# A change to a kernel

A Trainium2 kernel in raw Bass. Each change is traced through the code before it is run; then its result is given, and at the end why.

## The inputs

From the reference program:

~~~python
kernel_name = 'mk_gnn_preln_d4_gnn_r32_c96c5f'
~~~

The reference program's inputs, by name, type and shape:

~~~text
x: float32 [3125, 64]
src: int32 [100000]
dst: int32 [100000]
edge_type_200: int32 [100000]
edge_weight: float32 [100000]
L0_gnn_emb_rel: float32 [200, 64]
L0_gnn_loop_weight: float32 [64, 64]
L0_gnn_attn_w1: float32 [192, 64]
L0_gnn_attn_w2: float32 [64, 1]
L1_gnn_W_msg: float32 [64, 64]
L1_gnn_b_msg: float32 [64]
L1_gnn_W_upd: float32 [128, 64]
L1_gnn_b_upd: float32 [64]
L3_gnn_W_att: float32 [64, 512]
L3_gnn_att_src: float32 [8, 64]
L3_gnn_att_dst: float32 [8, 64]
L3_gnn_bias_att: float32 [64]
L3_gnn_W1: float32 [64, 128]
L3_gnn_b1: float32 [128]
L3_gnn_W2: float32 [128, 64]
L3_gnn_b2: float32 [64]
L3_gnn_ln1_g: float32 [64]
L3_gnn_ln1_b: float32 [64]
L3_gnn_ln2_g: float32 [64]
L3_gnn_ln2_b: float32 [64]
~~~

## The kernel

This version passes the check below. Parts that the changes do not touch are left out, as marked.

~~~python
from contextlib import ExitStack
import concourse.bass as bass
from concourse import mybir
ALU = mybir.AluOpType
ACT = mybir.ActivationFunctionType
AX_X = mybir.AxisListType.X
F32 = mybir.dt.float32
BF16 = mybir.dt.bfloat16
I32 = mybir.dt.int32
U8 = mybir.dt.uint8
P = 128
RING = 16
HALF = RING // 2
BIG = 1.0e38
LN_EPS = 1e-5
SM_EPS = 1e-16
def free(ap, dims, offset=0):
    return bass.AP(ap.tensor, ap.offset + offset, [list(ap.ap[0]), *[list(d) for d in dims]])
# ... lines 19 to 26 left out
):
    N, D = x.shape
    E = src.shape[0]
    RELS = emb_rel.shape[0]
    H = att_src.shape[0]
    NP = 125
    NB = N // NP
    assert NB * NP == N and D == 64
    C = -(-E // (P * RING)) * RING
    EP = P * C
# ... lines 37 to 39 left out
    TILES = -(-E // P)
    KP = -(-C // P) * P
    WN = 3
    WB = -(-NP // WN)
    NW = NB * WB
# ... lines 45 to 59 left out
    HD = H * D
    BANK = 512
    PERB = 4
    TW16 = 16
    NW16 = -(-N // TW16)
    K16 = -(-(TILES + NW16 - 1) // 8) * 8
    G16 = -(-K16 // P)
    CH = 8
    NCH = -(-TILES // CH)
    LT = NCH * CH
    SLOTS = 30
    assert LT == C and TW16 * H == P
    assert CH * (SLOTS - 2) - 1 >= NW16 + K16 - (TILES + NW16 - 1) + CH
    WIDE = 3 * N
    LOW = WIDE + 1
    LC = 512
    LG = 7
    LCHUNKS = EP // LC
# ... lines 78 to 80 left out
    assert LGROUPS * LG * LC == EP and MIX <= P
    def rows16(g):
        return min(P, K16 - g * P)
    ctx = ExitStack()
    with ctx:
        def sb(name, shape, dt=F32):
            return ctx.enter_context(nc.sbuf_tensor(name, shape, dt))
        def sem(name):
            return ctx.enter_context(nc.semaphore(name))
        def dram(name, shape, dt=F32):
            return nc.dram_tensor(name, shape, dt).ap()
        d_code = dram("d_code", (4, EP), U8)
        d_score = dram("d_score", (LCHUNKS, LC))
        d_dense = dram("d_dense", (EP, 3))
        d_pos = dram("d_pos", (OG, P), I32)
        d_blk = dram("d_blk", (NB, P, 2 * N))
        d_h3 = dram("d_h3", (N, D))
        d_stash = dram("d_stash", (NCH, P, CH * D))
        d_dst = dram("d_dst", (EP, 1))
        d_start = dram("d_start", (N, 1))
        d_wsum = dram("d_wsum", (EP, 1))
        d_tab = dram("d_tab", (3 * G16, P), I32)
        d_sum3 = dram("d_sum3", (EP, H))
# ... lines 104 to 110 stand in the diff
        ones = sb("ones", [P, P])
        ones_bf = ones.bitcast(BF16)
        tri = sb("tri", [NP, NP])
        iota_all = sb("iota_row", [P, max(KP, K16)])
# ... lines 115 to 117 left out
        zero_bf = sb("zero_bf", [P, BANK], BF16)
# ... lines 119 to 140 left out
        arena = sb("arena", [P, SLOTS * CH * D])
# ... lines 142 to 149 left out
        HT = arena[0:D, NB * D:NB * D + N].rearrange("p (b n) -> p b n", b=NB)
        at = NB * D + N
        look_t = arena[:, at:at + 4 * P].bitcast(BF16).rearrange("p (s m) -> p s m", s=2)
        CODES = 3 * LG * LC // 4
        at = 2 * CODES
# ... lines 155 to 162 left out
        big = sb("big", [P, NB * HD])
# ... lines 164 to 170 left out
        notst = over(P, C + 8)
        negst = over(P, C + 8)
        cf_sum = sb("cf_sum", [2 * H, P])
        cf_max = sb("cf_max", [2 * H, P])
        cb_sum = sb("cb_sum", [H, P])
        cb_max = sb("cb_max", [H, P])
# ... lines 177 to 192 left out
        qa = sb("qa", [P, K16 * H])
# ... lines 194 to 209 left out
        at = 12 * C
# ... lines 211 to 228 left out
        at = W + (W + 7 * CW + 1) // 2
# ... lines 230 to 252 left out
        TW = WG * P + 8
        rank_in = big[0:NP, 9 * TW:9 * TW + NW]
# ... lines 255 to 279 left out
        at = C * NB // 2
# ... lines 281 to 300 left out
        acc = big[:, 0:NB * HD]
        LAST_BASE = NB * HD - CH * D
        assert LAST_BASE + BANK == NB * HD and NW16 * D <= NB * HD
        base_at = vr_b[0:1, 0:K16 // CH].bitcast(I32)
        slot_at = gone[0:1, 0:K16].bitcast(I32)
        win_at = iota_all[0:1, 0:K16].bitcast(I32)
        marks = s_ring.rearrange("p (b s) m -> p b s m", b=2)
        eq_all = sb("eq16", [P, 2 * CH * TW16])
        eq16 = eq_all.rearrange("p (b s m) -> p b s m", b=2, s=CH)
        r16_f = eq_all[0:1, 0:NW16]
        TABS = 3 * G16
        need_at = bm_b[0:1, 0:K16 // CH].bitcast(I32)
        tab_c = eq_all[0:TABS, 0:P].bitcast(I32)
        tab_f = sb("tab_f", [P, TABS])
        SUMS = 4
        PG = 16
        W3 = H * C
        C2 = C // 2
        look_end = NB * D + N + 4 * P
        fa_half = [arena[:, look_end:look_end + C2 * H], arena[:, 0:C2 * H]]
        M_AT = HI_AT + C * NB // 4
        first_m, first_neg = qa[:, M_AT:M_AT + C], qa[:, M_AT + C:M_AT + 2 * C]
        last_m, last_neg = s_flat[:, 0:C], junk[:, 0:C]
        hT_post = qa[0:D, 0:NW16 * TW16]
        rep_at = NW16 * TW16
        REP = PG * TW16 * H
        self_rep = [qa[0:D, rep_at + j * REP:rep_at + (j + 1) * REP] for j in range(2)]
        assert W3 <= M_AT and M_AT + 2 * C <= qa.shape[1] and rep_at + 2 * REP <= qa.shape[1] and look_end + C2 * H <= AT0
        assert C2 * H <= NB * D + N and C <= RING * P
        NPG = -(-NW16 // PG)
        assert AT0 + 2 * PG * P <= SLOTS * CH * D
# ... lines 332 to 334 left out
        start_i = sb("start_i", [NP, NB], I32)
        last_i = sb("last_i", [NP, NB], I32)
        nfl = sb("nfl", [NP, 4, NB])
# ... lines 338 to 343 stand in the diff
        names = """consts preinc pads edges_in weights_in x_in vecs_in zero_ready fills_zero wtr wtr_sb vproj
            h_ready ht_psum ht_sb node_mm asd_sb codes_ready codes_out cnt_ready
            rows_in rows_tr rows_sb hist_s hist_used tri_in tri_done idx_ready
# ... lines 347 to 353 stand in the diff
            look_mm look_used look_sum blk_used ct_tr ct_sb ct_used
            rows_in_src srcf_ready lin_tr lin_sb dst_out start_out r16_in r16_tr k16_ready k16_tr k16_sb tab16_out
            rows16_in rows16_ready rows16_tr rows16_sb tabs_in h3_out stash_got0 stash_got1 stash_out0 stash_out1 chunk_ok
            places_ready chunk_in0 chunk_in1 chunk_in2 chunk_in3 acc_zero marks_ready step_mm step_added
            post_tr post_sb0 post_sb1 post_mm post_out
            code_in0 code_in1 lk_ready lk_hot lk_mm lk_prod lk_acc score_sb score_out score_in""".split()
        S = {n: sem(n) for n in names}
        def bank(j, parts, cols, at=0):
            return PS[0:parts, j * BANK + at:j * BANK + at + cols]
        def agg_psum():
            return free(PS[0:NP, 0:1], [[D, NB], [1, D]])
        def packed(t, w):
            return free(t[0:NP, 0, 0:1], [[w, NB], [1, w]])
        def col(buf, j, w):
            return free(buf[:, 0:1], [[w, C]], j)
# ... lines 369 to 371 left out
        al_rows = arena[:, SLOTS * CH * D - G16 * P * H:]
        PREFILL = (SLOTS * CH * D - G16 * P * H) // (CH * D)
        def al_cols(u):
            h, half = u // 2, u % 2
            first = half * PERB * P
            n = min(PERB * P, K16 - first)
            return free(qa[:, 0:1], [[H, n]], first * H + h), n
        def stash_turns(i):
            return i // 2 + 1
# ... lines 381 to 387 stand in the diff
        OV_BANK = 6
        block = ctx.enter_context(nc.Block())
        @block.sync
        def _(sp):
# ... lines 392 to 419 left out
            for j, v in enumerate((b_msg, b_upd, bias_att, b2, ln1_g, ln1_b, ln2_g, ln2_b)):
                sp.dma_start(vec[:, j, :], rows_on_all(v, P)).then_inc(S["vecs_in"], 16)
            sp.wait_ge(S["codes_ready"], 1)
            for j, t in enumerate(code_out):
                sp.dma_start(d_code[j].rearrange("(p c) -> p c", p=P), t).then_inc(S["codes_out"], 16)
            sp.dma_start(d_dense.rearrange("(p c) k -> p (c k)", p=P), big[:, 9 * C:12 * C]).then_inc(S["dense_out"], 16)
            sp.dma_start(d_dst.rearrange("(p c) k -> p (c k)", p=P), junk[:, 0:C]).then_inc(S["dst_out"], 16)
            sp.wait_ge(S["scan_ready"], 1)
            sp.dma_start(d_wsum.rearrange("(p c) k -> p (c k)", p=P), w_sum).then_inc(S["codes_out"], 16)
            def stash():
                for i in range(NCH):
                    h = i % 2
                    if i == FILL_AT + 2:
                        sp.wait_ge(S["fill_out"], 16 * NB * 2)
                        for j in range(2):
                            sp.dma_start(fa_half[j], d_fa3.rearrange("(p c) k -> p (c k)", p=P)[:, j * C2 * H:(j + 1) * C2 * H]).then_inc(S["fill_in"], 16)
# ... lines 436 to 442 stand in the diff
            sp.wait_ge(S["fill_out"], 16 * NB)
            sp.wait_ge(S["codes_out"], 16 * 5)
            sp.dma_start(fa0, d_fa0.rearrange("(p c) k -> p (c k)", p=P)).then_inc(S["fill_in"], 16)
            sp.wait_ge(S["alpha_ready"], 1)
            sp.dma_start(d_al0.rearrange("(p c) k -> p (c k)", p=P), qa[:, 0:C]).then_inc(S["alpha_out"], 16)
# ... lines 448 to 450 left out
            for b in range(BB):
                sp.dma_start(wide_in[:, b, :], d_blk[b, :, 0:N]).then_inc(S[f"blk_in{b}"], 16)
            with sp.Fori(0, (NB - 1) // BB - 1) as i:
                for b in range(BB):
                    sp.wait_ge(S["blk_used"], BB * i + (b + 1))
                    sp.dma_start(wide_in[:, b, :], d_blk[bass.ds(BB * i + (b + BB), 1), :, 0:N].rearrange("o p m -> p (o m)")).then_inc(S[f"blk_in{b}"], 16)
            sp.wait_ge(S["blk_used"], NB - BB)
            sp.dma_start(wide_in[:, 0, :], d_blk[NB - 1, :, 0:N]).then_inc(S["blk_in0"], 16)
            sp.wait_ge(S["blk_used"], NB)
            sp.wait_ge(S["ct_used"], 7 * (NB + 1))
            for t in range(2 * GROUPS * 3):
# ... lines 462 to 466 left out
                sp.dma_start(w_tile(j)[:, 0:nd, :], d_blk[PERB * g:PERB * g + nd, :, N + first * NP:N + first * NP + n].rearrange("b p m -> p b m")).then_inc(S[f"tile_in{j}"], 16)
            for j, v in enumerate((att_src, att_dst)):
# ... lines 469 to 472 left out
            sp.dma_start(d_h3.rearrange("(b p) f -> p b f", p=NP), Hn[:]).then_inc(S["h3_out"], 16)
            sp.wait_ge(S["ht_sb"], 3)
            sp.dma_start(d_hT, HT.rearrange("p b n -> p (b n)")).then_inc(S["ht_out"], 16)
# ... lines 476 to 485 stand in the diff
                if g >= 2:
                    sp.wait_ge(S["post_mul"], g - 1)
                n = (min(NW16, PG * (g + 1)) - PG * g) * TW16 * H
                sp.dma_start(self_rep[g % 2][:, 0:n], bass.AP(d_self.tensor, d_self.offset + g * REP, [[0, D], [1, n]])).then_inc(S[f"rep_in{g % 2}"], 16)
# ... lines 490 to 493 left out
        def _(pool):
# ... lines 495 to 501 left out
            nc.gpsimd.memset(zero_bf[:], 0.0)
            nc.gpsimd.memset(ones[:], 1.0)
            nc.gpsimd.memset(ident[:], 0.0)
# ... lines 505 to 507 left out
            nc.gpsimd.affine_select(out=ident[:], in_=ident[:], compare_op=ALU.not_equal, fill=1.0,
# ... lines 509 to 528 left out
            def tiles(table, first, end):
                for i in range(first, end):
                    h = i % 2
                    if i >= 2:
                        pool.wait_ge(S[f"stash_out{h}"], 16 * (stash_turns(i) - 1))
                    for s in range(CH):
                        pool.indirect_dma_start(ring[:, HALF * h + s, :], None, table,
                                                bass.IndirectOffsetOnAxis(ap=idx_lin[:, CH * i + s:CH * i + s + 1], axis=0)).then_inc(S[f"stash_got{h}"], 16)
            def node_rows(table, into, at):
                for b in range(NB):
                    pool.indirect_dma_start(into[:, b, :], None, table,
                                            bass.IndirectOffsetOnAxis(ap=at[:, b:b + 1], axis=0),
                                            bounds_check=EP - 1, oob_is_err=False).then_inc(S["nodes_in"], 16)
            def to_starts(table, vals, done):
                for b in range(NB):
                    pool.indirect_dma_start(table, bass.IndirectOffsetOnAxis(ap=start_i[:, b:b + 1], axis=0),
# ... lines 545 to 551 stand in the diff
            pool.wait_ge(S["k5_ready"], 1)
            pool.wait_ge(S["dense_out"], 16)
            for g in range(DG):
                pool.indirect_dma_start(drow[:, g * 3 * P:(g + 1) * 3 * P], None, d_dense,
                                        bass.IndirectOffsetOnAxis(ap=tk5_i[:, g:g + 1], axis=0)).then_inc(S["drows_in"], 16)
# ... lines 557 to 562 left out
            node_rows(d_wsum, free(norm[:, 0:1], [[1, NB], [1, 1]]), last_i)
# ... lines 564 to 569 left out
                pool.indirect_dma_start(dst16[0:n, g * P:(g + 1) * P], None, dst_rows,
                                        bass.IndirectOffsetOnAxis(ap=tk16_i[0:n, g:g + 1], axis=0)).then_inc(S["rows16_in"], 16)
            pool.wait_ge(S["h3_out"], 16)
            pool.wait_ge(S["lin_sb"], 1)
# ... lines 574 to 580 stand in the diff
            pool.wait_ge(S["alpha_out"], 16 * 2)
            alpha_rows = d_al3.rearrange("(t e) k -> t (e k)", e=P)
            for g in range(G16):
# ... lines 584 to 593 stand in the diff
                act.wait_ge(S["ln_var"], turn + 1)
                nc.scalar.activation(st[:, 2, :], st[:, 1, :], ACT.Sqrt).then_inc(S["ln_root"], 1)
            def turned(turn):
                act.wait_ge(S["ht_psum"], turn + 1)
# ... lines 598 to 603 left out
            def reload(c, need):
# ... lines 605 to 609 left out
                act.dma_start(arena[:, c % SLOTS * CH * D:(c % SLOTS + 1) * CH * D], d_stash[c]).then_inc(S[f"chunk_in{c % 4}"], 16)
# ... lines 611 to 615 left out
            act.dma_start(free(r16_f, [[1, NW16], [1, 1]]), bass.AP(d_start.tensor, d_start.offset, [[0, 1], [TW16, NW16], [1, 1]]), allow_slow_non_contiguous=True).then_inc(S["r16_in"], 16)
# ... lines 617 to 619 left out
            for g in range(LGROUPS):
                buf, done = codes[g % 2], S[f"code_in{g % 2}"]
                if g >= 2:
                    act.wait_ge(S["lk_prod"], LG * (g - 1))
                for j, q, first, n in ((0, 0, 0, NP), (1, 1, 0, TH), (2, 2, 0, 3 * NB), (3, 2, 3 * NB, 6)):
                    act.dma_start(buf[first:first + n, q, :], bass.AP(d_code.tensor, d_code.offset + j * EP + g * LG * LC, [[0, n], [1, LG * LC]])).then_inc(done, 16)
            act.wait_ge(S["lk_acc"], LCHUNKS)
            for g in range(2):
                n = min(P, LCHUNKS - P * g)
                nc.scalar.activation(score_sb[0:n, g, :], bank(5 + g, n, LC), ACT.Copy).then_inc(S["score_sb"], 1)
            act.wait_ge(S["score_sb"], 2)
# ... lines 631 to 637 stand in the diff
                act.wait_ge(S["drows_tr"], u + 1)
                n = min(PERB, 3 * DG - PERB * u) * P
                nc.scalar.activation(dcols[:, u * BANK:u * BANK + n], bank(u % 8, P, n), ACT.Copy).then_inc(S["drows_sb"], 1)
            act.wait_ge(S["kpos_sb"], 1)
# ... lines 642 to 644 left out
            act.wait_ge(S["exp_in"], 1)
            nc.scalar.activation(qa[:, 0:C], qa[:, 0:C], ACT.Exp).then_inc(S["exp_done"], 1)
            def part_out(i, c, u, p):
# ... lines 648 to 654 left out
                for q in range(3):
                    last = nc.scalar.activation(free(blk[:, 0:1], [[NP, NB], [WN, n], [1, WN]], q * N + p * QB * WN),
                                                free(PS[:, 0:1], [[1, NB], [BANK // 2, n], [NB, WN]], half * 3 * BANK + q * CW), ACT.Copy)
                if n < QB:
                    last = nc.scalar.activation(free(blk[:, 0:1], [[N, 3], [NP, NB], [1, WN - 1]], NP - WN + 1),
                                                free(PS[:, 0:1], [[CW, 3], [1, NB], [NB, WN - 1]], half * 3 * BANK + (QB - 1) * (BANK // 2) + NB), ACT.Copy)
                last.then_inc(S["share_sb"], 1)
            def store(i, c, u):
# ... lines 663 to 665 left out
                to = d_blk[b] if i is None else d_blk[bass.ds(2 * i + b, 1)].rearrange("o p m -> p (o m)")
                act.dma_start(to, wides[u][:, 0:2 * N]).then_inc(S[f"blk_out{u}"], 16)
            def agg_rows(i, n):
                act.wait_ge(S["agg_done"], n + 3 if i is None else 2 * i + (n + 3))
                to = agg_sb[:, n + 1, :] if i is None else agg_sb[:, bass.ds(2 * i + (n + 1), 1), :].rearrange("p a f -> p (a f)")
                nc.scalar.activation(to, bank(7, NP, D), ACT.Copy).then_inc(S["agg_out"], 1)
# ... lines 672 to 719 left out
            for u in range(G16 // PERB):
                n = min(PERB * P, K16 - PERB * P * u)
                last = nc.scalar.activation(dst16[:, u * BANK:u * BANK + n], bank(u, P, n), ACT.Copy)
# ... lines 723 to 730 left out
            act.wait_ge(S["look_sum"], LOOK_GROUPS + 1)
            act.wait_ge(S["tab16_out"], 16)
            act.dma_start(slot_at, d_tab[0:G16, :].rearrange("(o g) p -> o (g p)", o=1)[:, 0:K16]).then_inc(S["tabs_in"], 16)
# ... lines 734 to 749 stand in the diff
            for j in range(W3 // BANK, NB * HD // BANK):
                last = nc.scalar.activation(acc[:, j * BANK:(j + 1) * BANK], zero_bf[:], ACT.Copy)
            last.then_inc(S["acc_zero"], 1)
            act.wait_ge(S["ht_out"], 16)
            for c in range(PREFILL):
                reload(c, 0)
            for u in range(AL_UNITS):
                act.wait_ge(S["rows_tr"], u + 1)
                to, n = al_cols(u)
                nc.scalar.activation(to, bank(u % 8, P, n), ACT.Copy).then_inc(S["rows_sb"], 1)
            for c in range(PREFILL - 4, PREFILL):
                act.wait_ge(S[f"chunk_in{c % 4}"], chunk_count(c))
            for c in range(PREFILL):
                act.sem_inc(S["chunk_ok"], 1)
            for c in range(PREFILL, NCH):
# ... lines 765 to 770 stand in the diff
            n = N - PG * TW16 * (NPG - 1)
            act.wait_ge(S["post_mm"], NPG)
            nc.scalar.activation(free(HT[:, 0, 0:1], [[1, n]], PG * TW16 * (NPG - 1)), bank(4 + (NPG - 1) % 2, D, n), ACT.Copy).then_inc(S["post_out"], 1)
# ... lines 774 to 776 left out
            for j in range(-(-N // 500)):
                n = min(500, N - 500 * j)
# ... lines 779 to 782 left out
        def _(pe):
            def turn_nodes(turn):
                pe.wait_ge(S["h_ready"], turn + 1)
                for b in range(NB):
                    last = nc.tensor.transpose(bank(b // PERB, D, NP, (b % PERB) * P), Hn[:, b, :], ident[0:NP, 0:NP])
                last.then_inc(S["ht_psum"], 1)
                pe.wait_ge(S["ht_sb"], turn + 1)
            def zero_banks(first, n, parts=NP):
                for j in range(first, first + n):
                    nc.tensor.matmul(bank(j, parts, BANK), zero_bf[:, 0:parts], zero_bf[:], start=True, stop=True)
            pe.wait_ge(S["consts"], 1)
            pe.wait_ge(S["srcf_ready"], 1)
            for g in range(LT // P + 1):
                n = min(P, LT - g * P)
                tr = nc.tensor.transpose(bank(6 + g // PERB, P, n, g % PERB * P), srow_f[0:n, g * P:(g + 1) * P], ident[0:n, 0:n])
            tr.then_inc(S["lin_tr"], 1)
            pe.wait_ge(S["cnt_ready"], 1)
            nc.tensor.transpose(bank(4, 2 * H, P), chain_in[:, 0:2 * H], ident[:])
            nc.tensor.transpose(bank(4, H, P, P), chain_in[:, 2 * H:3 * H], ident[:]).then_inc(S["chain_tr"], 1)
            chains = [0]
            def chain(w, back=0):
                n = chains[0]
                pe.wait_ge(S["ends_ready"], n + 1)
                nc.tensor.transpose(bank(5, w, P), ends[:, 0:w], ident[:]).then_inc(S["ends_tr"], 1)
                pe.wait_ge(S["carry_in"], n + 1)
                nc.tensor.transpose(bank(6, P, w), carry_row[0:w, back:back + P], ident[0:w, 0:w]).then_inc(S["carry_tr"], 1)
# ... lines 809 to 815 left out
            nc.tensor.transpose(bank(5, D, D), wm[:], ident[0:D, 0:D]).then_inc(S["wtr"], 1)
# ... lines 817 to 841 left out
            pe.wait_ge(S["rank_in"], 1)
            for j in range(3):
                mm = nc.tensor.matmul(bank(j, P, NW // 3), ones[0:NP, :], rank_in[:, j * (NW // 3):(j + 1) * (NW // 3)], start=True, stop=True)
            mm.then_inc(S["r5_tr"], 1)
# ... lines 846 to 860 left out
            pe.wait_ge(S["k5_ready"], 1)
            for j in range(LCHUNKS):
# ... lines 863 to 865 left out
                if j == TABLES_AT:
                    pe.wait_ge(S["r16_in"], 16)
                    nc.tensor.matmul(bank(7, P, NW16), ones[0:1, :], r16_f, start=True, stop=True).then_inc(S["r16_tr"], 1)
                    pe.wait_ge(S["k16_ready"], 1)
                    nc.tensor.transpose(bank(4, TABS, P), tab_f[:], ident[:]).then_inc(S["k16_tr"], 1)
            look_sum_up(LCHUNKS - 1)
            pe.wait_ge(S["drows_in"], 16 * DG)
            pe.wait_ge(S["k5_ready"], 2)
            pe.wait_ge(S["score_sb"], 2)
            for u in range(D_UNITS):
                if u >= 8:
                    pe.wait_ge(S["drows_sb"], u - 7)
# ... lines 878 to 880 left out
                last.then_inc(S["drows_tr"], 1)
            pe.wait_ge(S["drows_sb"], D_UNITS)
            nc.tensor.transpose(bank(7, OG, P), k5[:, 5, WG:DG], ident[:]).then_inc(S["kpos_tr"], 1)
# ... lines 884 to 886 left out
            for g in range(DG):
                tr = nc.tensor.transpose(bank(g // PERB, P, P, g % PERB * P), arow[:, g * P:(g + 1) * P], ident[:])
            tr.then_inc(S["arows_tr"], 1)
# ... lines 890 to 945 left out
            def count_block(n, slot_no, i):
# ... lines 947 to 954 left out
                for g in range(7):
                    pe.wait_ge(S["ct_sb"], 7 * n + (g + 1))
                    for hi in range(PERB * g, min(PERB * g + PERB, NB)):
                        tr = nc.tensor.transpose(bank(4 + g % 4, NP, NP, (hi % PERB) * P),
                                                 blk_in[:, slot_no, hi * NP:(hi + 1) * NP], ident[0:NP, 0:NP])
                    tr.then_inc(S["ct_tr"], 1)
                    if g >= 2:
                        product(g - 2)
                nc.tensor.matmul(bank(7, 2, 2, 508), zero_bf[:, 0:2], zero_bf[:, 0:2], start=True, stop=True).then_inc(S["blk_used"], 1)
# ... lines 964 to 969 left out
            def turn_group(turn, g):
                pe.wait_ge(S["neigh_sb"], turn * GROUPS + g + 1)
                for b in range(PERB * g, min(PERB * g + PERB, NB)):
                    tr = nc.tensor.transpose(bank(0, NP, D, b * D), HT[:, b, :], ident[0:D, 0:D])
# ... lines 974 to 994 left out
            for g in range(G16):
                n = rows16(g)
                tr = nc.tensor.transpose(bank(g // PERB, P, n, g % PERB * P), dst16[0:n, g * P:(g + 1) * P], ident[0:n, 0:n])
            tr.then_inc(S["rows16_tr"], 1)
# ... lines 999 to 1006 left out
            def look_up(j, g):
                pe.wait_ge(S["look_t"], g + (1 + 2))
                pe.wait_ge(S["look_used"], g + 1)
                for s in range(CB):
                    for r in range(3):
                        mm = nc.tensor.matmul(bank(2 * j, P, HN, s * (BANK // 2)), look_t[0:NP, j, s * P:(s + 1) * P],
# ... lines 1013 to 1016 left out
                for j in range(2):
                    turn_hots(1 - j, 2 * i + (j + 1))
                    look_up(j, 2 * i + j)
# ... lines 1020 to 1026 stand in the diff
                if u >= 8:
                    pe.wait_ge(S["rows_sb"], u - 7)
                for g in range(u % 2 * PERB, min(u % 2 * PERB + PERB, G16)):
                    n = rows16(g)
                    tr = nc.tensor.transpose(bank(u % 8, P, n, g % PERB * P),
                                             free(al_rows[0:n, 0:1], [[H, P]], g * P * H + u // 2), ident[0:n, 0:n])
                tr.then_inc(S["rows_tr"], 1)
            pe.wait_ge(S["rows_sb"], AL_UNITS)
            pe.wait_ge(S["places_ready"], 1)
            for j in range(K16 // CH):
                pe.wait_ge(S["marks_ready"], j + 1)
                need = pe.value_load(need_at[:, j:j + 1], min_val=1, max_val=NCH)
                at = nc.values_load_multi_w_load_instructions(
                    slot_at[:, j * CH:(j + 1) * CH], engines=[mybir.EngineType.PE], min_val=0, max_val=(SLOTS * CH - 1) * D,
                    skip_runtime_bounds_check_because="a step's slot is a tile's number modulo the slots")[1]
                place = nc.values_load_multi_w_load_instructions(
                    win_at[:, j * CH:(j + 1) * CH], engines=[mybir.EngineType.PE], min_val=0, max_val=(CH - 1) * D,
                    skip_runtime_bounds_check_because="a window is at most one behind the window of the step before it")[1]
                if j >= SUMS:
                    pe.wait_ge(S["step_added"], j - SUMS + 1)
# ... lines 1047 to 1058 stand in the diff
                        tr = nc.tensor.transpose(bank(w % PG // PERB, D, P, w % PERB * P), acc[:, w * D:(w + 1) * D], ident[:])
                    tr.then_inc(S["post_tr"], 1)
                if g:
                    n = (min(NW16, PG * g) - PG * (g - 1)) * TW16
# ... lines 1063 to 1065 left out
                    for h in range(H):
                        mm = nc.tensor.matmul(bank(4 + (g - 1) % 2, D, n), watt[:, h * D:(h + 1) * D],
                                              free(arena[0:D, 0:1], [[P, n // TW16], [1, TW16]], AT0 + (g - 1) % 2 * PG * P + h * TW16),
# ... lines 1069 to 1071 left out
            for b in range(NB):
                tr = nc.tensor.transpose(bank(0, NP, D, b * D), HT[:, b, :], ident[0:D, 0:D])
            tr.then_inc(S["neigh_tr"], 1)
            turn_nodes(3)
            for j in range(-(-N // 500)):
                n = min(500, N - 500 * j)
# ... lines 1078 to 1084 left out
        def _(v):
            v_ = nc.vector
            done = [0]
            def go(ins, wait=True):
                done[0] += 1
                ins.then_inc(S["dve"], 1)
                if wait:
                    v.wait_ge(S["dve"], done[0])
            def mark(name):
                v.wait_ge(S["dve"], done[0])
                v.sem_inc(S[name], 1)
# ... lines 1096 to 1119 left out
            MAXOP, SUMOP, FILLOP = (ALU.add, ALU.max), (ALU.mult, ALU.add), (ALU.mult, ALU.max)
# ... lines 1121 to 1263 left out
            v.wait_ge(S["r5_tr"], 1)
            v.wait_ge(S["dense_out"], 16)
# ... lines 1266 to 1360 left out
            for j in range(LCHUNKS + 1):
                if j == TABLES_AT + 1:
                    window_tables()
                if j < LCHUNKS:
                    buf, o = codes[j // LG % 2], j % LG * LC
# ... lines 1366 to 1369 left out
                    v_.tensor_scalar(lk[0:TH, 1, j % 2, :], buf[0:TH, 1, o:o + LC], part_f[0:TH, 0:1], None, ALU.is_equal).then_inc(S["lk_hot"], 1)
                if j:
                    buf, o = codes[(j - 1) // LG % 2], (j - 1) % LG * LC
# ... lines 1373 to 1377 left out
            v.wait_ge(S["drows_in"], 16 * DG)
# ... lines 1379 to 1383 left out
            v.wait_ge(S["kpos_tr"], 1)
            go(v_.tensor_copy(pos_c[:], bank(7, OG, P)))
            mark("kpos_sb")
            def softmax0():
# ... lines 1388 to 1394 left out
                scan_one(q, b1, negst, cf_max, MAXOP, -BIG)
                scan_one(b1, b2, negst, cb_max, MAXOP, -BIG, 1)
                go(v_.tensor_tensor(q, q, b2, ALU.subtract))
                mark("exp_in")
                v.wait_ge(S["exp_done"], 1)
                scan_one(q, b1, notst, cf_sum, SUMOP, 0.0)
                scan_one(b1, b2, notst, cb_sum, FILLOP, 0.0, 1)
                go(v_.reciprocal(b0, b2))
                go(v_.tensor_tensor(q, q, b0, ALU.mult))
                mark("alpha_ready")
            def masks():
                for m, flags, back in ((first_m, notst[:, 0:C], 0), (last_m, notst[:, 1:C + 1], 1)):
                    go(v_.memset(m, 0.0))
                    at = heads(m, 0, 1, back)
                    go(v_.tensor_tensor_scan(at, heads(flags, 0, 1, back), at, 1.0, *FILLOP))
                go(v_.tensor_scalar(first_neg, first_m, 1.0, BIG, ALU.subtract, ALU.mult))
                go(v_.tensor_scalar(last_neg, last_m, 1.0, BIG, ALU.subtract, ALU.mult))
            def heads(t, j, w, back):
                if back:
                    return bass.AP(t.tensor, t.offset + j + (C - 1) * w, [list(t.ap[0]), [-w, C]])
                return free(t[:, 0:1], [[w, C]], j)
            def row_carry(buf, cf, ops, neutral, back, meanwhile=None):
                v.wait_ge(S["dve"], done[0])
                go(v_.tensor_copy(ends[:, 0:H], free(buf[:, 0:1], [[1, H]], 0 if back else (C - 1) * H)))
# ... lines 1419 to 1423 left out
                rim = P if back else 0
                go(v_.memset(carry_row[0:H, rim:rim + 1], neutral))
                def turned(t, first=0):
                    return bass.AP(t.tensor, t.offset + first + P - 1, [list(t.ap[0]), [-1, P]]) if back else t[:, first:first + P]
                go(v_.tensor_tensor_scan(turned(carry_row[0:H, :], 1 - back), turned(cf[0:H, :]), turned(bank(5, H, P)), neutral, *ops))
                mark("carry_in")
# ... lines 1430 to 1445 stand in the diff
                        go(v_.tensor_tensor_scan(free(sm[:, 0:1], [[H, C2]], h * C2 * H + j), notst[:, h * C2:(h + 1) * C2], free(fa_half[h][:, 0:1], [[H, C2]], j),
                                                 sm[:, (C2 - 1) * H + j:(C2 - 1) * H + j + 1] if h else 0.0, *SUMOP), False)
                    v.wait_ge(S["dve"], done[0])
# ... lines 1449 to 1476 stand in the diff
                    part = wa_tab[:, (2 * r + first) * DP:(2 * r + first + 1) * DP]
                    go(v_.tensor_copy(part, whole))
                    if r < 2:
                        go(v_.tensor_tensor(left, whole, part, ALU.subtract))
                    whole = left
            v.wait_ge(S["drows_sb"], D_UNITS)
            go(v_.tensor_copy(key_tab[:, 0:DP], d_lo))
            go(v_.tensor_scalar(key_tab[:, DP:2 * DP], d_c, -1.0, float(NP + 1), ALU.max, ALU.min))
# ... lines 1485 to 1502 left out
            def overflow(i, b, u):
# ... lines 1504 to 1506 left out
                with v.Fori(o0, o1) as k:
# ... lines 1508 to 1518 left out
                    for q in range(3):
                        to = blk[:, q, bass.ds(place, WN), :]
# ... lines 1521 to 1557 left out
            v.wait_ge(S["nodes_in"], 16 * NB)
# ... lines 1559 to 1581 left out
            go(v_.tensor_scalar(Hn[:], Hn[:], 0.0, None, ALU.max))
            mark("h_ready")
            v.wait_ge(S["node_mm"], 3)
            go(v_.tensor_copy(asd[:], bank(7, NP, 2 * H * NB).rearrange("p (b k) -> p b k", b=NB)))
# ... lines 1586 to 1592 stand in the diff
            go(v_.tensor_copy(src_left.rearrange("p (h g) -> p h g", h=H), free(asd[:, 0, 0:1], [[1, H], [2 * H, NB]])))
            for r in range(3):
                part = src_parts[:, r * HN:(r + 1) * HN]
                go(v_.tensor_copy(part, src_left))
                if r < 2:
                    go(v_.tensor_tensor(src_left, src_left, part, ALU.subtract))
# ... lines 1599 to 1604 left out
            def pick(j, g):
                v.wait_ge(S["look_mm"], g + (1 + 2))
                v.wait_ge(S["look_sum"], g + 1)
                v_.tensor_tensor(picked.rearrange("p (s h k) -> p s h k", s=CB, h=H),
                                 free(PS[:, 0:1], [[BANK // 2, CB], [NB, H], [1, NB]], 2 * j * BANK),
                                 hi_look[:, bass.ds(CB * g, CB), :, :], ALU.mult).then_inc(S["look_used"], 1)
            def sum_up(g):
                v.wait_ge(S["look_used"], g + (1 + 2))
                v_.tensor_reduce(qa[:, bass.ds(CB * H * g, CB * H)], picked.rearrange("p (s k) -> p s k", k=NB),
# ... lines 1614 to 1628 left out
            v.wait_ge(S["tabs_in"], 48)
            v.wait_ge(S["acc_zero"], 1)
            def step_marks(j):
# ... lines 1632 to 1634 left out
                go(v_.tensor_tensor(eq, free(iota_bf[:, 0:1], [[0, CH], [1, TW16]]),
                                    free(dst16[:, 0:1], [[1, CH], [0, TW16]], j * CH), ALU.is_equal))
                go(v_.tensor_tensor(marks[:, j % 2].rearrange("p s (h d) -> p s h d", h=H),
                                    free(eq_all[:, 0:1], [[TW16, CH], [0, H], [1, TW16]], j % 2 * CH * TW16),
                                    free(qa[:, 0:1], [[H, CH], [1, H], [0, TW16]], j * CH * H), ALU.mult))
                mark("marks_ready")
            go(v_.tensor_scalar(base_at, free(win_at, [[CH, K16 // CH]]), float(LAST_BASE), None, ALU.min))
            go(v_.tensor_tensor(win_at.rearrange("p (j s) -> p j s", s=CH), win_at.rearrange("p (j s) -> p j s", s=CH),
                                free(base_at, [[1, K16 // CH], [0, CH]]), ALU.subtract))
            mark("places_ready")
            step_marks(0)
# ... lines 1646 to 1658 stand in the diff
                if g == 0:
                    v.wait_ge(S["hT_in"], 16)
                if g >= 2:
                    v.wait_ge(S["post_mm"], g - 1)
                go(v_.tensor_tensor(sums_t.rearrange("p (w h t) -> p w h t", w=nw, h=H),
                                    free(self_rep[g % 2][:, 0:1], [[TW16 * H, nw], [1, H], [H, TW16]]),
                                    free(hT_post[:, 0:1], [[TW16, nw], [0, H], [1, TW16]], PG * TW16 * g), ALU.mult))
                mark("post_mul")
                v.wait_ge(S["post_tr"], g + 1)
                go(v_.tensor_tensor(sums_t, sums_t, PS[0:D, 0:nw * P], ALU.add))
# ... lines 1669 to 1703 left out
~~~

## The check

Each version is built for the chip and then run in the instruction-level simulator with its race detector on. The run must end, and the outputs must be finite and agree with the reference within bounds. A version can fail by a data race, a semaphore race, a deadlock, NaN or inf, wrong values, a read of memory that it has not written, or a refusal by the build. The simulator fills memory that was never written with NaN and refuses most reads of bytes that still belong to an earlier tile.

## Change 1, to the kernel above

~~~diff
--- before.py
+++ after.py
@@ -104,7 +104,8 @@
         d_self = dram("d_self", (NW16 * TW16, H))
         d_hT = dram("d_hT", (D, N))
         d_fa0 = dram("d_fa0", (EP, 1))
-        d_fa3, d_fb3 = dram("d_fa3", (EP, H)), dram("d_fb3", (EP, H))
+        d_fa3, d_max3 = dram("d_fa3", (EP, H)), dram("d_max3", (EP, H))
+        d_esc = dram("d_esc", (NW16 * TW16, H))
         d_al0, d_al3 = dram("d_al0", (EP, 1)), dram("d_al3", (EP, H))
         PS = ctx.enter_context(nc.psum_tensor("PS", [P, 8 * BANK], F32))
         ident = sb("ident", [P, P])
@@ -338,6 +339,11 @@
         asd = sb("asd", [NP, NB, 2 * H])
         nmx = sb("nmx", [NP, NB, H])
         nself = sb("nself", [NP, NB, H])
+        nsum = sb("nsum", [NP, NB, H])
+        WH = NW16 // 2
+        esc_w = asd[0:WH, :, :].rearrange("p b k -> p (b k)")[:, 0:2 * P]
+        esc = eq_all[:, 0:NW16]
+        assert 2 * WH == NW16 and 2 * P <= NB * 2 * H and NW16 <= 2 * CH * TW16
         ends = sb("ends", [P, 2 * H])
         carry_row = sb("carry_row", [2 * H, P + 1])
         carry = sb("carry", [P, 2 * H])
@@ -347,7 +353,7 @@
             ends_ready ends_tr carry_in carry_tr chain_tr scan_ready scan_out
             nodes_in fill_out fill_in alpha_ready alpha_out tab_ready dve
             ln_var ln_root x_done out_done watt_in wasd_ready ff1 ff1_sb exp_in
-            exp_done nmx_ready own_out self_in self_out ht_out hT_in rep_in0 rep_in1 post_mul dense_out rank_in r5_tr k5_ready drows_in drows_tr drows_sb kpos_tr kpos_sb
+            exp_done nmx_ready max_out self_out esc_tr ht_out hT_in rep_in0 rep_in1 post_mul dense_out rank_in r5_tr k5_ready drows_in drows_tr drows_sb kpos_tr kpos_sb
             pos_out pos_in dense_ready hot_ready one_ready part_done share_sb blk_out0 blk_out1 agg_done agg_out arows_in arows_tr
             blk_ready ov_hot ov_ready ov_mm ov_used r5_row r5_col
             blk_in0 blk_in1 blk_in2 tile_in0 tile_in1 tile_in2 tile_used neigh_sb neigh_tr look_hot look_tr look_t
@@ -381,7 +387,9 @@
         def chunk_count(c):
             return 16 * (c // 4 + 1)
         assert NCH % 2 == 0
-        FILL_AT, LOOK_AT, ROWS_AT = 24, 40, 58
+        FILL_AT, LOOK_AT, ROWS_AT, NODES_AT = 24, 40, 50, 84
+        EXP_AT, NODE_STEP = 92, K16 // CH - 7
+        assert EXP_AT - 2 < NODE_STEP
         def of_part(i, c, m=1):
             return m * c if i is None else 2 * PARTS * m * i + m * c
         assert QB * BANK // 2 <= 3 * BANK and 3 * CW <= BANK // 2
@@ -436,7 +444,7 @@
                     sp.wait_ge(S[f"stash_got{h}"], CH * 16 * stash_turns(i))
                     sp.dma_start(d_stash[i], ring[:, HALF * h:HALF * (h + 1), :].rearrange("p s f -> p (s f)")).then_inc(S[f"stash_out{h}"], 16)
             sp.wait_ge(S["zero_ready"], 1)
-            for d in (d_fa0, d_fa3, d_fb3):
+            for d in (d_fa0, d_fa3):
                 flat = d.rearrange("e k -> (e k)")
                 for j in range(d.shape[1]):
                     sp.dma_start(flat[j * EP:(j + 1) * EP].rearrange("(p c) -> p c", p=P), zrow[:]).then_inc(S["fills_zero"], 16)
@@ -476,10 +484,9 @@
             pad = zero_bf[0:NW16 * TW16 - N, 0:2 * H].bitcast(F32)
             sp.dma_start(d_self[N:NW16 * TW16, :], pad).then_inc(S["self_out"], 16)
             sp.wait_ge(S["ht_out"], 16)
+            sp.dma_start(d_esc[N:NW16 * TW16, :], pad).then_inc(S["self_out"], 16)
             stash()
-            sp.wait_ge(S["nodes_in"], 16 * NB * 2)
-            sp.dma_start(d_self[0:N, :].rearrange("(b p) k -> p b k", p=NP), packed(nmx, H)).then_inc(S["self_out"], 16)
-            sp.wait_ge(S["self_out"], 32)
+            sp.wait_ge(S["self_out"], 64)
             sp.wait_ge(S["marks_ready"], K16 // CH)
             sp.dma_start(hT_post[:, 0:N], d_hT).then_inc(S["hT_in"], 16)
             for g in range(NPG):
@@ -545,7 +552,7 @@
                                             vals(b), None,
                                             bounds_check=EP - 1, oob_is_err=False).then_inc(S[done], 16)
             pool.wait_ge(S["idx_ready"], 1)
-            pool.wait_ge(S["fills_zero"], 16 * (1 + 2 * H))
+            pool.wait_ge(S["fills_zero"], 16 * (1 + H))
             for b in range(NB):
                 pool.indirect_dma_start(d_fa0, bass.IndirectOffsetOnAxis(ap=start_i[:, b:b + 1], axis=0), nfl[:, 1, b:b + 1], None,
                                         bounds_check=EP - 1, oob_is_err=False).then_inc(S["fill_out"], 16)
@@ -574,7 +581,6 @@
             tiles(d_h3, 0, FILL_AT)
             pool.wait_ge(S["asd_sb"], 1)
             to_starts(d_fa3, lambda b: asd[:, b, H:2 * H], "fill_out")
-            to_starts(d_fb3, lambda b: packed(nself, H)[:, b, :], "own_out")
             tiles(d_h3, FILL_AT, LOOK_AT)
             pool.wait_ge(S["look_sum"], LOOK_GROUPS + 1)
             tiles(d_h3, LOOK_AT, ROWS_AT)
@@ -584,10 +590,13 @@
                 n = rows16(g)
                 pool.indirect_dma_start(al_rows[0:n, g * P * H:(g + 1) * P * H], None, alpha_rows,
                                         bass.IndirectOffsetOnAxis(ap=tk16_i[0:n, g:g + 1], axis=0)).then_inc(S["rows_in"], 16)
-            tiles(d_h3, ROWS_AT, NCH)
+            tiles(d_h3, ROWS_AT, NODES_AT)
             pool.wait_ge(S["nmx_ready"], 1)
+            pool.wait_ge(S["max_out"], 16)
+            node_rows(d_max3, packed(nmx, H), last_i)
             pool.wait_ge(S["scan_out"], 16)
-            node_rows(d_sum3, packed(nmx, H), start_i)
+            node_rows(d_sum3, packed(nsum, H), last_i)
+            tiles(d_h3, NODES_AT, NCH)
         @block.scalar
         def _(act):
             def root(turn):
@@ -631,7 +640,7 @@
             for g in range(2):
                 n = min(P, LCHUNKS - P * g)
                 act.dma_start(d_score[g * P:g * P + n, :], score_sb[0:n, g, :]).then_inc(S["score_out"], 16)
-            act.wait_ge(S["fills_zero"], 16 * (1 + 2 * H))
+            act.wait_ge(S["fills_zero"], 16 * (1 + H))
             act.wait_ge(S["score_out"], 32)
             act.dma_start(qa[:, 0:C], d_score.rearrange("j m -> (j m)").rearrange("(p c) -> p c", p=P)).then_inc(S["score_in"], 16)
             for u in range(D_UNITS):
@@ -734,16 +743,14 @@
             act.dma_start(win_at, d_tab[G16:2 * G16, :].rearrange("(o g) p -> o (g p)", o=1)[:, 0:K16]).then_inc(S["tabs_in"], 16)
             act.dma_start(free(need_at, [[1, K16 // CH], [1, 1]]), bass.AP(d_tab.tensor, d_tab.offset + 2 * G16 * P + CH - 1, [[0, 1], [CH, K16 // CH], [1, 1]]),
                           allow_slow_non_contiguous=True).then_inc(S["tabs_in"], 16)
-            act.wait_ge(S["own_out"], 16 * NB)
-            act.dma_start(big[:, W3:2 * W3], d_fb3.rearrange("(p c) k -> p (c k)", p=P)).then_inc(S["self_in"], 16)
             act.wait_ge(S["exp_in"], 2)
-            nc.scalar.activation(qa[:, 0:W3], qa[:, 0:W3], ACT.Exp)
-            act.wait_ge(S["exp_in"], 3)
-            nc.scalar.activation(big[:, W3:2 * W3], big[:, W3:2 * W3], ACT.Exp).then_inc(S["exp_done"], 1)
-            act.wait_ge(S["alpha_ready"], 2)
+            act.dma_start(d_max3.rearrange("(p c) k -> p (c k)", p=P), big[:, 0:W3]).then_inc(S["max_out"], 16)
+            nc.scalar.activation(qa[:, 0:W3], qa[:, 0:W3], ACT.Exp).then_inc(S["exp_done"], 1)
+            act.wait_ge(S["exp_done"], 2)
             act.dma_start(d_al3.rearrange("(p c) k -> p (c k)", p=P), qa[:, 0:W3]).then_inc(S["alpha_out"], 16)
             act.wait_ge(S["scan_ready"], 2)
             act.dma_start(d_sum3.rearrange("(p c) k -> p (c k)", p=P), big[:, W3:2 * W3]).then_inc(S["scan_out"], 16)
+            act.wait_ge(S["max_out"], 16)
             for j in range(W3 // BANK):
                 nc.scalar.activation(acc[:, j * BANK:(j + 1) * BANK], zero_bf[:], ACT.Copy)
             act.wait_ge(S["scan_out"], 16)
@@ -765,6 +772,20 @@
                 reload(c, c - 2)
                 act.wait_ge(S[f"chunk_in{c % 4}"], chunk_count(c))
                 act.sem_inc(S["chunk_ok"], 1)
+                if c == EXP_AT:
+                    act.wait_ge(S["exp_in"], 3)
+                    nc.scalar.activation(packed(nmx, NB * H)[:, 0, :], packed(nmx, NB * H)[:, 0, :], ACT.Exp)
+                    nc.scalar.activation(packed(nself, NB * H)[:, 0, :], packed(nself, NB * H)[:, 0, :], ACT.Exp).then_inc(S["exp_done"], 1)
+                    act.wait_ge(S["alpha_ready"], 2)
+                    for d, t in ((d_self, nself), (d_esc, nmx)):
+                        act.dma_start(d[0:N, :].rearrange("(b p) k -> p b k", p=NP), packed(t, H)).then_inc(S["self_out"], 16)
+                if c == EXP_AT + 3:
+                    act.wait_ge(S["self_out"], 64)
+                    act.dma_start(esc_w.rearrange("p (g k) -> p g k", g=2), d_esc.rearrange("(g w t) h -> w g (t h)", g=2, t=TW16)).then_inc(S["tabs_in"], 16)
+            act.wait_ge(S["tabs_in"], 64)
+            for g, t in enumerate((nsum, nmx)):
+                ins = nc.scalar.copy(packed(t, NB * H)[0:WH, 0, 0:P].rearrange("p (h t) -> p h t", h=H), free(esc_w[:, 0:1], [[1, H], [H, TW16]], g * P))
+            ins.then_inc(S["exp_done"], 1)
             for g in range(NPG - 1):
                 act.wait_ge(S["post_mm"], g + 1)
                 nc.scalar.activation(free(HT[:, 0, 0:1], [[1, PG * TW16]], PG * TW16 * g), bank(4 + g % 2, D, PG * TW16), ACT.Copy).then_inc(S["post_sb0"], 1)
@@ -1020,7 +1041,7 @@
             turn_hots(1, LOOK_GROUPS - 1)
             look_up(0, LOOK_GROUPS - 2)
             look_up(1, LOOK_GROUPS - 1)
-            for back in (0, 0, 1, 0, 1):
+            for back in (0, 0, 1, 0):
                 chain(H, back)
             pe.wait_ge(S["rows_in"], 16 * G16)
             for u in range(AL_UNITS):
@@ -1047,12 +1068,18 @@
                 pe.wait_ge(S["chunk_ok"], need)
                 nc.tensor.matmul(bank(j % SUMS, P, BANK), zero_bf[:, 0:P], zero_bf[:], start=True, stop=True)
                 for s in range(CH):
+                    if s % 3 == 1:
+                        nc.tensor.matmul(bank(7, P, BANK), zero_bf[:, 0:P], zero_bf[:], start=True, stop=True)
                     mm = nc.tensor.matmul(PS[:, bass.ds(place[s] + j % SUMS * BANK, D)], marks[:, j % 2, s, :], arena[:, bass.ds(at[s], D)],
                                           start=False, stop=False, skip_group_check=True)
                 mm.then_inc(S["step_mm"], 1)
-            pe.wait_ge(S["step_added"], K16 // CH)
+            pe.wait_ge(S["exp_done"], 4)
+            for g, t in enumerate((nsum, nmx)):
+                tr = nc.tensor.transpose(bank(6, P, WH, g * WH), packed(t, NB * H)[0:WH, 0, 0:P], ident[0:WH, 0:WH])
+            tr.then_inc(S["esc_tr"], 1)
             for g in range(NPG + 1):
                 if g < NPG:
+                    pe.wait_ge(S["step_added"], K16 // CH + g + 1)
                     if g:
                         pe.wait_ge(S["post_sb1"], g)
                     for w in range(PG * g, min(NW16, PG * (g + 1))):
@@ -1430,16 +1457,15 @@
                 v.wait_ge(S["carry_tr"], n + 1)
                 go(v_.tensor_copy(carry[:, 0:H], bank(6, P, H)))
                 chains[0] += 1
-            def scan_heads(buf, flags, cf, ops, neutral, mask, fix, back=0):
+            def scan_heads(buf, vals, flags, cf, ops, neutral, mask, fix, back=0):
                 for j in range(H):
-                    at = heads(buf, j, H, back)
-                    go(v_.tensor_tensor_scan(at, heads(flags, 0, 1, back), at, neutral, *ops), False)
+                    go(v_.tensor_tensor_scan(heads(buf, j, H, back), heads(flags, 0, 1, back), heads(vals, j, H, back), neutral, *ops), False)
                 row_carry(buf, cf, ops, neutral, back)
                 for j in range(H):
                     go(v_.scalar_tensor_tensor(col(buf, j, H), mask, carry[:, j:j + 1], col(buf, j, H), *fix), False)
                 v.wait_ge(S["dve"], done[0])
             def softmax3(slope):
-                q, sm, own = qa[:, 0:W3], big[:, 0:W3], big[:, W3:2 * W3]
+                q, sm, total = qa[:, 0:W3], big[:, 0:W3], big[:, W3:2 * W3]
                 v.wait_ge(S["fill_in"], 16 * 3)
                 for h in range(2):
                     for j in range(H):
@@ -1449,28 +1475,33 @@
                 row_carry(sm, cf_sum, SUMOP, 0.0, 0, lambda: v_.tensor_tensor(q, q, sm, ALU.add))
                 for j in range(H):
                     go(v_.scalar_tensor_tensor(col(q, j, H), first_m, carry[:, j:j + 1], col(q, j, H), ALU.mult, ALU.add), False)
-                v.wait_ge(S["self_in"], 16)
-                go(v_.scalar_tensor_tensor(own.rearrange("p (c k) -> p c k", k=H), free(notst[:, 0:1], [[1, C], [0, H]]), -BIG,
-                                           own.rearrange("p (c k) -> p c k", k=H), ALU.mult, ALU.add))
+                v.wait_ge(S["dve"], done[0])
                 go(v_.scalar_tensor_tensor(q, q, slope, q, ALU.mult, ALU.max))
-                go(v_.tensor_tensor(sm, q, own, ALU.max))
-                scan_heads(sm, negst[:, 0:C], cf_max, MAXOP, -BIG, first_neg, MAXOP)
-                scan_heads(sm, negst[:, 1:C + 1], cb_max, MAXOP, -BIG, last_neg, MAXOP, 1)
+                scan_heads(sm, q, negst[:, 0:C], cf_max, MAXOP, -BIG, first_neg, MAXOP)
+                scan_heads(sm, sm, negst[:, 1:C + 1], cb_max, MAXOP, -BIG, last_neg, MAXOP, 1)
+                go(v_.tensor_copy(first_neg, notst[:, 0:C]))
                 go(v_.tensor_tensor(q, q, sm, ALU.subtract))
                 mark("exp_in")
-                go(v_.tensor_tensor(own, own, sm, ALU.subtract))
-                go(v_.tensor_scalar(own, own, -200.0, None, ALU.max))
+                v.wait_ge(S["exp_done"], 2)
+                scan_heads(total, q, first_neg, cf_sum, SUMOP, 0.0, first_m, SUMOP)
+                mark("scan_ready")
+            def node_terms():
+                top, shift = free(asd[:, 0, 0:1], [[1, NB * H]]), free(asd[:, 0, 0:1], [[1, NB * H]], NB * H)
+                found, own, total = (free(t[:, 0, 0:1], [[1, NB * H]]) for t in (nmx, nself, nsum))
+                v.wait_ge(S["nodes_in"], 16 * NB * 3)
+                go(v_.tensor_tensor(top, found, own, ALU.max))
+                for t in (found, own):
+                    go(v_.tensor_tensor(shift, t, top, ALU.subtract))
+                    go(v_.tensor_scalar(t, shift, -200.0, None, ALU.max))
                 mark("exp_in")
-                v.wait_ge(S["exp_done"], 2)
-                go(v_.tensor_tensor(sm, q, own, ALU.add))
-                scan_heads(sm, notst[:, 0:C], cf_sum, SUMOP, 0.0, first_m, SUMOP)
-                scan_heads(sm, notst[:, 1:C + 1], cb_sum, FILLOP, 0.0, last_m, FILLOP, 1)
-                go(v_.tensor_scalar(sm, sm, SM_EPS, float(H), ALU.add, ALU.mult))
-                go(v_.reciprocal(sm, sm))
-                go(v_.tensor_tensor(q, q, sm, ALU.mult))
+                v.wait_ge(S["exp_done"], 3)
+                go(v_.tensor_tensor(total, total, found, ALU.mult))
+                go(v_.tensor_tensor(total, total, own, ALU.add))
+                go(v_.tensor_scalar(total, total, SM_EPS, float(H), ALU.add, ALU.mult))
+                go(v_.reciprocal(top, total))
+                for t in (found, own):
+                    go(v_.tensor_tensor(t, t, top, ALU.mult))
                 mark("alpha_ready")
-                go(v_.tensor_tensor(own, own, sm, ALU.mult))
-                mark("scan_ready")
             softmax0()
             def split(first, left, whole):
                 for r in range(3):
@@ -1586,7 +1617,8 @@
             go(v_.tensor_tensor(packed(nself, H), asd[:, :, 0:H], asd[:, :, H:2 * H], ALU.add))
             go(v_.scalar_tensor_tensor(packed(nself, H), packed(nself, H), 0.2, packed(nself, H), ALU.mult, ALU.max))
             mark("asd_sb")
-            go(v_.memset(nmx[:], 1.0 / H))
+            go(v_.memset(nmx[:], -BIG))
+            go(v_.memset(nsum[:], 0.0))
             mark("nmx_ready")
             go(v_.tensor_copy(iota_look.rearrange("p (c s) -> p c s", s=CB), free(iota_row[:, 0:1], [[1, W], [0, CB]])))
             go(v_.tensor_copy(ident_bf, ident[:]))
@@ -1646,13 +1678,25 @@
             for j in range(K16 // CH):
                 if j + 1 < K16 // CH:
                     step_marks(j + 1)
+                if j == NODE_STEP:
+                    node_terms()
                 base = v.value_load(base_at[:, j:j + 1], min_val=0, max_val=LAST_BASE)
                 v.wait_ge(S["step_mm"], j + 1)
                 if j:
                     v.wait_ge(S["step_added"], j)
                 v_.tensor_tensor(acc[:, bass.ds(base, BANK)], acc[:, bass.ds(base, BANK)], bank(j % SUMS, P, BANK), ALU.add).then_inc(S["step_added"], 1)
             v.wait_ge(S["step_added"], K16 // CH)
+            v.wait_ge(S["esc_tr"], 1)
+            go(v_.tensor_copy(esc, bank(6, P, NW16)))
+            def scale_sums(g):
+                nw = min(NW16, PG * (g + 1)) - PG * g
+                to = acc[:, PG * D * g:PG * D * g + nw * D].rearrange("p (w f) -> p w f", f=D)
+                go(v_.tensor_tensor(to, to, free(esc[:, 0:1], [[1, nw], [0, D]], PG * g), ALU.mult))
+                mark("step_added")
+            scale_sums(0)
             for g in range(NPG):
+                if g + 1 < NPG:
+                    scale_sums(g + 1)
                 nw = min(NW16, PG * (g + 1)) - PG * g
                 sums_t = arena[0:D, AT0 + g % 2 * PG * P:AT0 + g % 2 * PG * P + nw * P]
                 v.wait_ge(S[f"rep_in{g % 2}"], 16 * (g // 2 + 1))
~~~

### Trace

1. Hunks in order.
- DRAM: `d_fb3` goes; `d_max3` and `d_esc` come.
- SBUF: `nsum` comes (800 bytes a partition); `esc_w` is laid over `asd`, `esc` over `eq_all`.
- Semaphores: `own_out`, `self_in` out; `max_out`, `esc_tr` in.
- Constants: ROWS_AT 50, NODES_AT 84, EXP_AT 92, NODE_STEP.
- sync: one fewer zero fill, a `d_esc` pad, `self_out` wait 64.
- - pool: fill count, `to_starts` of own removed, two `node_rows` now before tile chunk 84.
- scalar: `d_max3` store, one Exp, earlier `d_al3`, node Exp and stores inside the reload loop, two copies.
- tensor: four chains, bank 7 zero matmuls, two transposes to bank 6, a per-group wait.
- vector: `scan_heads` takes `vals`, `softmax3` shortened, `node_terms`, new memsets, `scale_sums`.

2. Sizes. `TW16 * H == P` gives H=8. `LT == C`, C divisible by 16 and by 28, 2·8·C at most NB·512, and a reload loop that must reach 95 give C=784, NCH=98, E between 98305 and 100352. Seven `ct_sb` groups and the triple block loop point to NB=25, N=3125; r32 then gives E=100000. TILES=782, NW16=196, WH=98, K16=984, 123 steps, G16=8, PREFILL=(15360-8192)/512=14, NPG=13, NODE_STEP=116. The new asserts hold: 2·98=196, 256 ≤ 400, 196 ≤ 256, 90 < 116.

3. Fills and chains. `fills_zero` gets 1+8 DMAs and both printed waits ask 16·9. `row_carry` runs for the fill, max forward, max back and sum: directions 0,0,1,0, as PE's tuple. The removed own parts leave no printed wait on `own_out` or `self_in`.

4. softmax3 data. Is `q` safe while scans write `sm`? `scan_heads(sm, q, ...)` writes a different region, and the new `v.wait_ge(S["dve"], done[0])` orders the carry fix before the slope. The back scan reads `sm` in place after the wait closing the first. `first_neg` is overwritten with `notst` only after both max scans; `first_m` stays for the sum's fix. ACT's Exp covers `qa[:, 0:W3]`, and `W3 <= M_AT` keeps the masks out. `total` is first written by its scans, before any read. After the sum scan, the last edge of a node holds the whole sum, so `last_i` suits both gathers.

5. `sm` and `qa` reuse. `d_max3` is stored from big[:,0:W3] after `exp_in` 2; DVE does not write `sm` again, and ACT zeroes `acc` only after `act.wait_ge(S["max_out"], 16)`. `total` is covered by the `scan_out` wait before the rest is cleared. ACT overwrites `qa` with `al_cols` after it waited `scan_ready` 2 (DVE done with q), and rows can only arrive after `alpha_out` 32 (store done). Closed from both sides.

6. Node gathers. `nmx` is memset to -BIG and `nsum` to 0 before `nmx_ready`; Pool waits that, then `max_out` and `scan_out`. Nodes without edges keep the defaults: found - top clips to -200, sum 0, finite. `nodes_in` totals 16·25·3, the count DVE waits for, and the first third was consumed before `nmx_ready`. Pool at 84 depends on ACT lines that precede its reloads, so no loop arises there.

7. Reload loop against `node_terms`: can they lock? ACT at c=92 has raised `chunk_ok` to 14+79=93, then waits `exp_in` 3. DVE reaches j=116 only after `step_mm` 116, that is, step 115 done. Step 115's `need` is that of item 927, where tile + window is about 927. The new assert covers only reload(92)'s own need of 90, not this. Evenly spread edges put four tiles to a window: tile about 741.6, window 185, chunk 92, need 93. That is exactly 93. If that sum is exactly 927, then to need 94, tile 744 must still lie in window 183, so nodes under 2944 would own 95232 edges against an expected 94208. The spread of that count is about 74, so 14 deviations for random destinations. The table code and the input draw are left out; with uniform destinations the wait is met. A strongly skewed graph would hang here.

8. First and last turns round it. DVE at j=0 and j=115 never enters `node_terms`. At 116 it has made marks 117, marks `exp_in`, waits `exp_done` 3; ACT supplies it, then waits `alpha_ready` 2, which `node_terms` marks without needing PE. ACT resumes at c=93; PE step 116 then gets its chunk. At c=95 ACT waits `self_out` 64: sync pads 32 (before `stash`) plus its own two stores 32. Chunks end at 97, so the c=95 load does happen.

9. `esc_w` over `asd`. DVE uses `asd` as top and shift until the `alpha_ready` mark; ACT loads `esc_w` after that. The earlier DMA reads of `asd` ended before `fill_in`, which softmax3 waited on. `tabs_in` goes to 64 after DVE passed its wait at 48, so that wait is unambiguous. All 3136 rows of `d_esc` are written (pad 11 rows, 3125 from `nmx`) before the read. The copies overwrite `nmx` only after its store completed through `self_out` 64.

10. Layout. `esc_w[w, g*128 + t*8 + h]` becomes `[w, h*16+t]`; the transpose gives partition h·16+t, column g·98+w, which is the marks order "(h d)" and acc's window w. Partition steps stay in dim 0. `packed(t, NB*H)` spans 25·200 before being sliced at index 0 to 200 columns; the sliced access lies in the tile. Whether the constructor checks the wider pattern is not printed, and the Trainium skill does not say.

11. Two instructions, one increment. The second Exp and the second copy carry `exp_done`; the Trainium skill describes ScalarE's queue as strict FIFO, so the earlier one precedes it. Values 1 to 4 are each raised once, in order; PE waits 4.

12. PSUM. Bank 7 zero matmuls sit beside steps in banks 0-3; the Trainium skill confines a first matmul's clearing to its own bank, so partial sums survive. Bank 7's last reader was ACT, drained by `rows_sb`. Bank 6's transposes come after the chains were copied; DVE reads it after `esc_tr`, and PE's next work waits `step_added` 124, raised after that copy.

13. `scale_sums`. DVE marks 124 for group 0, 125 before treating group 0, up to 136 for group 12; PE waits 123+g+1. Group g+1 writes columns PE is not reading. `esc` is written after the last marks used `eq_all`, on the same engine with a wait. Each sum is multiplied by exp(mx-top)/(denominator·H), and the own term likewise, which equals the former alpha.

14. Weighing. No certain fault was found. The riskiest new place is the meeting of EXP_AT and NODE_STEP, where chunk 92 is just enough; `act.sem_inc(S["chunk_ok"], 1)` ahead of `if c == EXP_AT:` closes it for uniform edges. A hang there is the main alternative, then a refusal of the wide pattern. The forecast is a pass.

Verdict before the run: it passes the check (chance of passing: 77 in 100).

### Result

The version failed with a data race.

~~~text
PsumBankConflict: PSUM bank conflict (core 0): PE WRITE(PS) and the earlier DVE READ(PS) both use PSUM bank 6, partitions 0-31, and nothing orders them: the earlier instruction is DVE instruction #2801 and engine PE is only synchronized with DVE instructions through #2800.
Prior Instruction I-29370 : DVE TensorCopy wait:S[carry_tr]>=10 out=[dt.float32@carry_set:[[16, 128], [1, 8]]] in=[dt.float32@PS_set+3072:[[4096, 128], [1, 8]]]  update:S[dve]++1
Current Instruction I-8777 :  PE Matmult out=[dt.float32@PS_set+3072:[[4096, 128], [1, 128]]] in=[dt.float32@ident_set:[[128, 128], [1, 128]], dt.float32@arena_set+7171:[[15360, 128], [8, 128]]] start_tensor_calc=True stop_tensor_calc=True is_transpose=True tile_size=(128, 128) tile_position=(0, 0) 
~~~

## Trying a fix

PE's transpose into bank 6 (`PS_set+3072` is 6 * 512) is unordered with DVE instruction #2801, the carry copy that waits `carry_tr` 10. The transpose reads `arena_set+7171`, which is 7168 + 3: unit u=6 of `al_rows`, written to `bank(u % 8, ...)` with no bank wait while u < 8. The copy ends the sum chain. Formerly `alpha_out`, and so `rows_in`, followed `alpha_ready` 2, marked after all scans. Now ACT stores `d_al3` after `act.wait_ge(S["exp_done"], 2)`, before the sum chain's copy need be done; that changed line set it off. Bank 5 is covered by `carry_in`. PE needs a signal raised after the last copy: `scan_ready` 2. Waiting on PE keeps the early store and gathers.

~~~diff
--- before.py
+++ after.py
@@ -1044,4 +1044,5 @@
             for back in (0, 0, 1, 0):
                 chain(H, back)
+            pe.wait_ge(S["scan_ready"], 2)
             pe.wait_ge(S["rows_in"], 16 * G16)
             for u in range(AL_UNITS):
~~~

`mark("scan_ready")` waits for every earlier `dve` count, so PE learns that the copy out of bank 6 is complete before unit 0. DVE needs only `carry_tr` from PE to reach that mark, and PE has issued it, so no cycle arises. ACT already waits for the same count. What remains is a fault hidden behind this one: the `EXP_AT` and `NODE_STEP` meeting, with one chunk of margin or none, or the later escape transposes. Chance of passing: 82 in 100.

The patched version deadlocked.

~~~text
DeadlockException: Deadlock detected!
simulate(): machine quiescent with 9 timeline(s) still parked — deadlock:
  Core 0: DVE waits for PE, PE waits for ACT, ACT waits for DVE.
  The program has branches, so an instruction said to be still to come may never run.
  Core 0: DVE is stuck at I-32060 (EventSemaphore, just before kernel.py:1688): step_mm (Sem239) is 115 and must be >= 116. PE I-24367 (Matmult, kernel.py:1074) would add 1, but comes 19 instructions after I-24276, where PE is stuck; 7 more instructions would add to it.
  Core 0: PE is stuck at I-24276 (Matmult, kernel.py:1070): chunk_ok (Sem231) is 93 and must be >= 94. ACT I-4742 (EventSemaphore, just before kernel.py:619) would add 1, but comes 6 instructions after I-4732, where ACT is stuck; 4 more instructions would add to it.
[cut]
~~~

### A second try, on top of the first

The bank 6 conflict is gone; a deadlock that it hid now shows, at the meeting step 7 examined. `chunk_ok` is 93 = 14 + 79: ACT has raised it for c=92 and, by the lines below, waits `exp_in` 3. DVE would mark that at j=116, but is at `step_mm` >= 116, so PE must finish step 115, whose `need` is 94, not 93. The fault is `K16 // CH - 7`. Step j places items up to 8j + 7, and a tile's number likely never exceeds its item's, so its need is at most j + 1. A repair must give `NODE_STEP` <= `EXP_AT` + 1, keeping `EXP_AT - 2 < NODE_STEP`. Raising `EXP_AT` to 94 would serve this graph only, at the last place c=97 allows; `NODE_STEP` = `EXP_AT` = 92 does not depend on the edges.

~~~diff
--- before.py
+++ after.py
@@ -389,6 +389,6 @@
         assert NCH % 2 == 0
         FILL_AT, LOOK_AT, ROWS_AT, NODES_AT = 24, 40, 50, 84
-        EXP_AT, NODE_STEP = 92, K16 // CH - 7
-        assert EXP_AT - 2 < NODE_STEP
+        EXP_AT, NODE_STEP = 92, 92
+        assert EXP_AT - 2 < NODE_STEP <= EXP_AT + 1
         def of_part(i, c, m=1):
             return m * c if i is None else 2 * PARTS * m * i + m * c
~~~

DVE enters `node_terms` after step 91, which needs at most 92 chunks where ACT gives 93 before it waits; `reload(92, 90)` needs only earlier steps. Chunk 92 is in `d_stash` only after Pool issued the node gathers ahead of chunk 84, so `nodes_in` has no cycle either. The left-out body of `reload` could ask for more than its argument suggests. The larger risk is a fault in the escape tables, the transposes or the scaled sums, which no run has reached yet. Chance of passing: 80 in 100.

The patched version passed the check.

The pass confirms the wait before the row transposes and, on this graph, the turn at step 92. Both cure. The first also holds units 0 to 5, whose banks need no wait; the second gives up the later turn that the change chose. "Serve this graph only" is too strong, and so is "must give": `EXP_AT` 94 serves any graph whose step 115 needs at most 95. The bound j + 1 rests on left-out table code. The patched version was not run on a chip.

## Why change 1 failed

The deciding rule is in the message and the Trainium skill's PSUM page: a TensorE write and a VectorE read of one bank and quadrant must be ordered. Before the change, `act.wait_ge(S["alpha_ready"], 2)` ahead of the `d_al3` store implied that the sum chains were over, so `rows_in` implied it too.

The second fault follows another rule: an engine's queue runs in order, so while ACT waits inside the reload loop, every later `chunk_ok` increment stands behind that wait. What DVE and PE still have to do before the wait is met may need only the chunks already signalled.

On a chip an overlap raises an error or spoils the carry; whether timing brings one is not run.

The trace in hindsight. Step 12 went wrong. It checked bank 6 only for the new `esc` transposes: "Bank 6's transposes come after the chains were copied". That holds for them, but no step asked which bank the row units `u % 8` use between the last chain and the steps.

Step 5 noted that "rows can only arrive after `alpha_out` 32" and counted it as protection for `qa`. It did not ask what the earlier `alpha_out` had guaranteed besides. Step 3 counted the chains but did not follow PE past the last one.

Step 7 found the right place and the 93 signalled chunks, and saw that the assert does not cover step 115. Its estimate of that step's need, "That is exactly 93", was one too low: the run shows 94. So the check's own graph hangs there, not only "a strongly skewed graph", and step 14's "just enough" fails with it. With no margin, an estimate from an even spread over left-out table code could not carry "the wait is met".

To carry over. When a change lets a store or signal go earlier, list everything the old wait implied, and for each PSUM bank that a later engine reuses find the wait that orders it after the bank's last reader, here the copy after the last carry chain. When a change puts a wait inside a loop that feeds other engines, bound what they need before it is met by a rule that holds for any input, not by an average.
